# A change to a kernel

A Trainium2 kernel in raw Bass. Each change is traced through the code before it is run; then its result is given, and at the end why.

## The inputs

From the reference program:

~~~python
kernel_name = 'mk_prb_d2_jaxref_r4_2d12f4'
~~~

The reference program's inputs, by name, type and shape:

~~~text
L0_attn_x: float32 [1, 2048, 512]
L0_attn_Wqkv: float32 [512, 1536]
L0_attn_bqkv: float32 [1536]
L0_attn_Wo: float32 [512, 512]
L0_attn_bo: float32 [512]
L0_ffn_Wg: float32 [2, 512]
L0_ffn_W0a: float32 [1024, 512]
L0_ffn_b0a: float32 [1024]
L0_ffn_W0b: float32 [512, 1024]
L0_ffn_b0b: float32 [512]
L0_ffn_W1a: float32 [1024, 512]
L0_ffn_b1a: float32 [1024]
L0_ffn_W1b: float32 [512, 1024]
L0_ffn_b1b: float32 [512]
L1_attn_log_decay: float32 [16]
L1_attn_Wq: float32 [512, 512]
L1_attn_Wk: float32 [512, 512]
L1_attn_Wv: float32 [512, 512]
L1_attn_Wo: float32 [512, 512]
L1_attn_Wg1: float32 [512, 32]
L1_attn_Wg2: float32 [32, 512]
L1_attn_norm_w: float32 [512]
L1_ffn_w1: float32 [1408, 512]
L1_ffn_w2: float32 [1408, 512]
L1_ffn_w3: float32 [512, 1408]
~~~

## The kernel

This version passes the check below. Parts that the changes do not touch are left out, as marked.

~~~python
from contextlib import ExitStack
import numpy as np
import concourse.bass as bass
from concourse import mybir
F32 = mybir.dt.float32
F32R = mybir.dt.float32r
BF16 = mybir.dt.bfloat16
U32, I32 = mybir.dt.uint32, mybir.dt.int32
ALU = mybir.AluOpType
ACT = mybir.ActivationFunctionType
AX = mybir.AxisListType
P = 128
T = 2048
D = 512
KT = D // P
CH = 512
NCH = T // CH
NH = 16
HD = D // NH
HPG = P // HD
TT = CH // P
QT = T // P
# ... lines 23 to 29 left out
class Stage:
# ... lines 31 to 42 left out
    def sem(self, name):
        self.sems.append(self.nc.alloc_semaphore(f"{self.name}_{name}"))
        return self.sems[-1]
# ... lines 46 to 55 left out
        self.eng, self.sem, self.base, self.n = eng, sem, base, 0
# ... lines 57 to 67 left out
def feat(ap):
    return ap.rearrange("(k p) t -> p k t", p=P)
# ... lines 70 to 75 left out
class WeightSplit:
    def __init__(self, st, width, pieces, depth=4, stage=None):
        if stage is None:
            stage = [st.sb(f"wstage{i}", [P, width])[:] for i in range(depth)]
        self.pieces, self.stage, self.depth = pieces, stage, len(stage)
        self.loaded = [st.sem(f"w_loaded{i}") for i in range(self.depth)]
        self.hi_done = st.sem("w_hi_done")
        self.lo_done = st.sem("w_lo_done")
# ... lines 84 to 123 left out
        self.cut, self.made, self.stored = st.sem("q_cut"), st.sem("q_made"), st.sem("q_stored")
# ... lines 125 to 191 left out
def three_passes(pe, out, wh, wl, xh, xl, first, last):
    pe.matmul(out, wh, xh, start=first, stop=False)
    pe.matmul(out, wh, xl, start=False, stop=False)
    return pe.matmul(out, wl, xh, start=False, stop=last)
# ... lines 196 to 203 left out
class TokenNorm:
    LINKS = 5
    def __init__(self, st, x, xh, xl, ident, turned_out, eps, raw=None):
        self.raw = x if raw is None else raw
        self.x, self.xh, self.xl, self.ident, self.out, self.eps = x, xh, xl, ident, turned_out, eps
        self.halves = st.sb("ln_halves", [P, TT, 6])
        self.mv = [st.sb(f"ln_mv{i}", [P, TT, 2]) for i in range(2)]
        self.root, self.inv, self.tmp = (st.sb(n, [P, TT]) for n in ("ln_root", "ln_inv", "ln_tmp"))
# ... lines 212 to 251 left out
    def low(self, dve, c, k):
        dve.wait_ge(self.xh_ready, c * KT + k + 1)
        dve.tensor_tensor(self.xl[c % 2][:, k, :], self.out[:, k, :], self.xh[c % 2][:, k, :].bitcast(F32),
                          ALU.subtract).then_inc(self.xl_ready, 1)
class Early:
    def __init__(self, st):
        self.wah, self.wbh = st.sb("wah", [P, 2, KT * FH], F32R), st.sb("wbh", [P, 2, KT * FH], F32R)
# ... lines 259 to 262 left out
    def operands(t):
        return t[0:KROWS, 1, :].rearrange("p (h t) -> p h t", h=2)
# ... lines 265 to 279 left out
def normed_qkv_stage(nc, early, carried, w_d, bqk_d, bv_d, x_d, cst_d, wg_d, diff, xn_d, qh_d, ql_d, kh_d, kl_d, v_d, alibi):
    NQK, NP = 2 * KT, 2 * KT + TT
    STATS_AT, ROOT_AT, NORM_AT, GATES_AT, TURN_AT, HIGH_AT, LOW_AT = 0, 1, 2, 4, 5, 6, 7
    with Stage(nc, "qkv") as st:
# ... lines 284 to 286 left out
        ws = WeightSplit(st, D, [(w_d[k * P:(k + 1) * P, s], wh[:, k, s], wl[:, k, s]) for s, k in thirds[:2 * KT]]
# ... lines 288 to 292 left out
        xh, xl = ([t[:, 0, i * KT * CH:(i + 1) * KT * CH].rearrange("p (k t) -> p k t", k=KT) for i in range(2)]
# ... lines 294 to 300 left out
        acc = st.ps("acc", [P, 4, CH])
# ... lines 302 to 305 left out
        made, taken = st.sem("made"), st.sem("taken")
        hi_ready, lo_ready = st.sem("hi_ready"), st.sem("lo_ready")
# ... lines 308 to 314 left out
        def _(sp):
# ... lines 316 to 323 left out
            sp.dma_start(early.cst[:], cst_d).then_inc(ident_in, 16)
# ... lines 325 to 328 left out
            for c in range(NCH):
# ... lines 330 to 333 left out
                for m in range(NQK):
                    sp.wait_ge(lo_ready, c * NQK + m + 1)
# ... lines 336 to 345 left out
                sp.wait_ge(taken, (c + 1) * NP)
                sp.dma_start(rows_of(v_d, c), vb[:]).then_inc(v_stored, 16)
# ... lines 348 to 352 left out
        def _(pe):
            pe.wait_ge(ident_in, 16)
            norm.turn(pe, 0)
            for c in range(NCH):
                pe.wait_ge(norm.xl_ready, (c + 1) * KT)
                for m in range(NP):
                    n = c * NP + m
                    if c == 0 and m % KT == 0:
                        ws.wait(pe, m + KT)
                    if n >= 4:
                        pe.wait_ge(taken, n - 3)
# ... lines 364 to 373 left out
                    last.then_inc(made, 1)
# ... lines 375 to 377 left out
        def _(act):
            def xn_high(c):
                if c >= 2:
                    act.wait_ge(made, (c - 1) * NP)
# ... lines 382 to 393 left out
            for c in range(NCH):
                for m in range(NQK):
                    n = c * NQK + m
                    act.wait_ge(taken, c * NP + m + 1)
                    if n >= 4:
                        act.wait_ge(qk_stored[m % 4], n // 4 * 32)
                    act.activation(hi[:, m % 4, :], full[:, m % 4, :], ACT.Copy).then_inc(hi_ready, 1)
# ... lines 401 to 406 left out
        def _(dve):
# ... lines 408 to 411 left out
            def low(n):
                dve.wait_ge(hi_ready, n + 1)
                dve.tensor_tensor(lo[:, n % 4, :], full[:, n % 4, :], hi[:, n % 4, :].bitcast(F32),
                                  ALU.subtract).then_inc(lo_ready, 1)
            def gates(c):
                for t in range(TT):
# ... lines 418 to 421 left out
                    dve.tensor_tensor_reduce(out=product[:], in0=x[c % 2][:, t, :], in1=wg[:, 0, :], scale=1.0, scalar=0.0,
                                             op0=ALU.mult, op1=ALU.add, accum_out=diff[:, n:n + 1]).then_inc(gated, 1)
# ... lines 424 to 429 left out
            for i, t in enumerate((early.ident, early.neg_q)):
                dve.tensor_copy(t[:], early.cst[:, i, :]).then_inc(bf_ready, 1)
            dve.wait_ge(wg_in, 16)
            dve.tensor_tensor(wg[:, 0, :], wg[:, 0, :], wg[:, 1, :], ALU.subtract).then_inc(wg_ready, 1)
# ... lines 434 to 436 left out
            for c in range(NCH):
                for m in range(NP):
                    dve.wait_ge(made, c * NP + m + 1)
                    if m < NQK:
                        n = c * NQK + m
                        if n >= 4:
                            dve.wait_ge(lo_ready, n - 3)
                        dve.tensor_scalar(full[:, m % 4, :], acc[:, m % 4, :], bqk[:, m:m + 1],
                                          float(HD) ** -0.5 if m < KT else 1.0,
                                          ALU.add, ALU.mult).then_inc(taken, 1)
                        if m:
                            low(n - 1)
                    else:
# ... lines 450 to 454 left out
                        dve.tensor_tensor(vb[:, t, :], acc[:, m % 4, :], bv[:], ALU.add).then_inc(taken, 1)
# ... lines 456 to 476 left out
MAIN = [(c, kt) for c in range(NCH) for kt in range(TT * (c + 1))]
UNITS = [(t, g) for t in range(QT) for g in range(t // TT + 1)]
NS = len(MAIN)
# ... lines 480 to 485 stand in the diff
def main_span(c, kt):
    off = max(kt - TT * c, 0) * P
    return off, min(off, CH - 2 * P)
# ... lines 489 to 491 left out
def units_ahead(g):
    return min(FIRST_LEAD + 2 * g, g + LEAD, NPAIR * NS)
# ... lines 494 to 497 left out
def last_unit_of(n):
    return n // NCH * NS + CHUNK_END[n % NCH] - 1
def on_diagonal(g):
    c, kt = MAIN[g % NS]
    return kt >= TT * c
def masked_by_vector(v):
    t, g = UNITS[v % NS]
    return v >= NS and g == t // TT
class ScoreRing:
# ... lines 507 to 512 stand in the diff
                self.order.append(("places", 0))
            self.order.append(("score", g))
            self.order += [("unit", v) for v in range(units_ahead(g), units_ahead(g + 1))]
        self.banks, self.freed, user = {}, {}, {}
        for i, product in enumerate(self.order):
            pair = sorted((2 * i % RING_BANKS, (2 * i + 1) % RING_BANKS))
            self.banks[product] = pair
            self.freed[product] = [user.get(b) for b in pair]
            user.update({b: (*product, h) for h, b in enumerate(pair)})
# ... lines 522 to 526 left out
    def parts(self, ring, product):
        low, high = self.banks[product]
# ... lines 529 to 536 left out
class Router:
    PAD, PARTS, COLS = 16, 5, 3 * NT
    def __init__(self, st, rt, room, lanes, cst_d, out):
        self.rt, self.cst_d, self.out = rt, cst_d, out
        taken = [0]
# ... lines 542 to 550 left out
        self.counts = self.counts_all.rearrange("p (a b) -> p a b", a=self.PARTS)
        self.rank, self.place, self.base = take(NT), take(QT), take(1)
        self.passed = take(QT * (NT + 1)).rearrange("p (t j) -> p t j", t=QT)
# ... lines 554 to 559 stand in the diff
        self.step, self.placed = st.sem("route_step"), st.sem("route_placed")
        self.summed, self.sums_taken = st.sem("route_summed"), st.sem("route_sums_taken")
        self.joined = st.sem("route_joined")
# ... lines 563 to 575 left out
    def ranks(self, pe):
# ... lines 577 to 586 left out
    def places(self, dve):
# ... lines 588 to 591 left out
        rt, first = self.rt, self.counts[:, 0, self.PAD:]
# ... lines 593 to 614 left out
        whole = self.passed[:, :, 0:NT]
        dve.tensor_tensor(tiles, whole, by_tile(self.tile, NT), ALU.mult).then_inc(self.placed, 1)
        dve.tensor_scalar(lanes, whole, self.token[:, 0:1], None, ALU.mult).then_inc(self.placed, 1)
# ... lines 618 to 627 left out
    def join(self, dve):
        tiles, lanes, ones = (self.sums[:, i * NT:(i + 1) * NT] for i in range(3))
        dve.wait_ge(self.sums_taken, 1)
        chain = Chain(dve, self.joined, 0)
        chain.link(dve.tensor_tensor(self.empty, ones, self.dump, ALU.mult))
# ... lines 633 to 639 stand in the diff
        vs = [st.sb(f"vs{i}", [P, QT, 4 * HD]) for i in range(2)]
        probs = st.sb("probs", [P, 4, 2, CH])
        maxes = st.sb("maxes", [P, 2, QT, NCH])
# ... lines 643 to 648 left out
        ring = st.ps("ring", [P, RING_BANKS, CH])
        rg = ScoreRing()
# ... lines 651 to 653 left out
        v_in, row_in = ([st.sem(f"{n}{i}") for i in range(2)] for n in ("v_in", "row_in"))
        second_in = st.sem("second_in")
        late_in = [st.sem(f"late_in{i}") for i in range(2)]
# ... lines 657 to 669 stand in the diff
        def move_rows(eng, n, heads=(0, 1)):
            p, c = divmod(n, NCH)
            eng.wait_ge(rows_ready, n + 1)
# ... lines 673 to 676 left out
        def moved_at(n):
            made = step_of_unit(min(last_unit_of(n) + (MAX_LAG if last_unit_of(n) >= FIRST_LEAD else 0), NG - 1))
# ... lines 679 to 690 left out
        first, late, whole = slice(0, T - CH), slice(T - CH, T), slice(0, T)
        keys_ahead, keys_behind = slice(0, T // 2), slice(T // 2, T)
        @block.sync
        def _(sp):
            def store(p, c):
                n = p * NCH + c
                sp.wait_ge(copied, n + 1)
                for h in range(2):
                    o, s = (HD, 0) if h == 0 else (2 * HD, 3 * HD)
                    sp.dma_start(att_d[(p * 2 + h) * HD:(p * 2 + h + 1) * HD, c * CH:(c + 1) * CH],
# ... lines 701 to 706 stand in the diff
            move_rows(sp, 1)
            for g in range(NG):
                p, (c, kt) = g // NS, MAIN[g % NS]
                for i in range(NN):
# ... lines 711 to 716 left out
                if p and g % NS == COPY_AT and p + 1 < NPAIR:
                    sp.wait_ge(summed, p * NS)
                    keys(sp, p + 1, keys_ahead, pair_in[(p + 1) % 2])
                    keys(sp, p + 1, keys_behind, late_in[(p + 1) % 2])
                    queries(sp, p + 1, late, late_in[(p + 1) % 2])
                    load_values(sp, p + 1, v_in[(p + 1) % 2])
# ... lines 723 to 740 stand in the diff
                    pe.wait_ge(router.sums_taken, 1)
            def unit_product(v):
                p, (t, g) = v // NS, UNITS[v % NS]
                par = p % 2
                width, cover = unit_span(t, g)
                if p and v % NS == 0:
# ... lines 747 to 763 left out
            def score(g):
# ... lines 765 to 774 left out
                for h in rg.heads(("score", g)):
                    wait_freed(("score", g), h)
# ... lines 777 to 779 left out
            def sums(g):
# ... lines 781 to 784 left out
                if kt == 0 and n:
                    pe.wait_ge(copied, n)
                for h in range(2):
                    last = pe.matmul(outp[v_cols(h), off:CH], vs[p % 2][:, kt, v_cols(h)],
                                     probs[:, g % 4, h, off:CH], start=kt == 0, stop=kt == TT * (c + 1) - 1,
                                     skip_group_check=True)
                last.then_inc(summed, 1)
            for v in range(FIRST_LEAD):
# ... lines 793 to 803 stand in the diff
                        unit_product(v)
                if first:
                    sums(first - 2)
                    sums(first - 1)
# ... lines 808 to 810 left out
        def _(act):
            def copy_out(p, c):
                n = p * NCH + c
                act.wait_ge(summed, p * NS + CHUNK_END[c])
# ... lines 815 to 820 stand in the diff
                p, (c, kt) = g // NS, MAIN[g % NS]
# ... lines 822 to 827 stand in the diff
                    if on_diagonal(g):
                        act.wait_ge(masked, 2 * masks_before(g) + i + 1)
                    else:
                        act.wait_ge(scored, 2 * g + i + 1)
# ... lines 832 to 839 stand in the diff
                return table.rearrange("p (a c) -> p a c", a=1).to_broadcast([P, hs.stop - hs.start, P])
            def take(v):
                t, g = UNITS[v % NS]
                width, _ = unit_span(t, g)
                dve.wait_ge(unit_made, v + 1)
                if masked_by_vector(v):
                    for hs, banks in rg.parts(ring, ("unit", v)):
                        block = banks[:, :, width - P:width]
# ... lines 848 to 859 left out
            def finish_max(n, link):
# ... lines 861 to 870 left out
                if link == 2:
                    ins = dve.tensor_tensor(split[:, 1].bitcast(F32R), negmax[:], split[:, 0], ALU.subtract)
                if link == 3:
                    if n >= 2:
                        dve.wait_ge(row_in[n % 2], n // 2 * ROW_MOVES)
# ... lines 876 to 881 stand in the diff
                if kind == "score" and on_diagonal(n):
                    mask(n)
                if kind == "unit":
                    take(n)
                    if n - 1 in last_units and n > FIRST_LEAD:
                        finish_max(last_units[n - 1], 2)
                        finish_max(last_units[n - 1], 3)
# ... lines 889 to 894 stand in the diff
                    router.count(dve)
                if kind == "ranks":
                    router.take_ranks(dve)
                    router.places(dve)
                if kind == "places":
                    router.take_sums(dve)
                    router.join(dve)
        @block.gpsimd
        def _(pool):
            pool.memset(turned[:], 0.0).then_inc(turned_set, 1)
            for i in range(2):
                pool.memset(vs[i][:].rearrange("p t (a b) -> p t a b", b=HD)[:, :, 0:4:3, :], 1.0).then_inc(ones_set, 1)
# ... lines 907 to 912 left out
            pool.wait_ge(early.v_stored, NCH * 16)
# ... lines 914 to 919 left out
def attention_constants():
# ... lines 921 to 928 left out
    k = np.stack([np.stack([hi[h] * one, pos, lo[h] * one, pos, one, one]) for h in range(NH)])
    return cst, q.reshape(NH * 4, T), k.reshape(NH * 6, T)
class Carried:
    def __init__(self, st):
        self.h, self.l = st.sb("h", [P, KT, D], F32R), st.sb("l", [P, KT, D], F32R)
        self.dist, self.ld_f = st.sb("dist", [P, P]), st.sb("ld_f", [P, NH])
class ExpertWeights:
    def __init__(self, st, early, carried, up_d, down_d, wo_d):
# ... lines 937 to 943 stand in the diff
            return ([(d, self.wah[:, e, s], self.wal[:, e, s]) for d, s in up]
                    + [(d, self.wbh[:, e, s], self.wbl[:, e, s]) for d, s in down])
        self.first, self.second = pieces(0), pieces(1)
        self.first += [(wo_d[k * P:(k + 1) * P, :], self.woh[:, k, :], self.wol[:, k, :]) for k in range(KT)]
# ... lines 948 to 957 stand in the diff
        inv, spread = st.sb("inv", [P, CH]), st.sb("spread", [P, KT, P])
        y = st.sb("y", [P, 4, D])
        acc = st.ps("acc", [P, 4, D])
        wide = [st.ps(f"wide{i}", [P, KT, HC]) for i in range(2)]
# ... lines 962 to 996 stand in the diff
                if n + 2 < NHC:
                    load_rows(n + 2)
        @block.tensor
        def _(pe):
# ... lines 1001 to 1072 stand in the diff
                    dve.wait_ge(made, i + 1)
                    dve.tensor_tensor(y[:, i % 4, :], y[:, i % 4, :], acc[:, i % 4, :], ALU.add).then_inc(added, 1)
        @block.gpsimd
        def _(pool):
            pool.wait_ge(clamped, 1)
            for j in range(2):
                gather(pool, xg[j][:], xn_d, rt, j).then_inc(gathered, 16)
            ws.lo_all(pool)
            pool.wait_ge(gathered, 2 * 16)
def spread_heads():
    row, k, m = np.arange(P)[:, None, None] % 32, np.arange(KT)[None, :, None], np.arange(P)[None, None, :]
    return (row == k * HPG + m // HD).astype(np.float32)
def experts_stage(nc, w, rt, xg, carried, next_d, ident, ba_d, bb_d, bo_d, xn_d, x1a_d, x1_d):
    HT, WV_AT = FT // 2, range(2, 2 + 3 * KT, 3)
    with Stage(nc, "moe") as st:
# ... lines 1088 to 1096 left out
        gathered, fetched, stored = ([st.sem(f"{n}{i}") for i in range(k)]
# ... lines 1098 to 1182 left out
        def _(act):
            def x_high(j):
# ... lines 1185 to 1187 left out
                act.activation(xth[j % 2][:], xt[:], ACT.Copy).then_inc(xh_ready, 1)
# ... lines 1189 to 1193 left out
            def h_high(j, half):
# ... lines 1195 to 1197 left out
                act.activation(hth[:, half], ht[:, half], ACT.Copy).then_inc(hh_ready, 1)
# ... lines 1199 to 1203 left out
            for j in range(NT):
# ... lines 1205 to 1211 left out
                if j in WV_AT:
                    k = WV_AT.index(j)
                    act.wait_ge(wv_in, (k + 1) * 16)
                    act.activation(carried.h[:, k, :], wv_raw[:], ACT.Copy).then_inc(wv_high, 1)
        @block.vector
        def _(dve):
            def x_low(j):
                dve.wait_ge(xh_ready, j + 1)
                dve.tensor_tensor(xtl[j % 2][:], xt[:], xth[j % 2][:].bitcast(F32), ALU.subtract).then_inc(xl_ready, 1)
            def select(j):
                if j:
                    dve.wait_ge(z_ready, 2 * j)
                dve.scalar_tensor_tensor(out=bsel[:].rearrange("p a n -> p (a n)"), in0=ba[:, 0, :], scalar=rt.f0[:, j:j + 1],
                                         in1=ba[:, 1, :], op0=ALU.mult, op1=ALU.add).then_inc(selected, 1)
# ... lines 1226 to 1331 left out
class Kept:
    def __init__(self, st):
        self.up = [st.sb(f"up{i}", [P, GT, KT, P], F32R) for i in range(2)]
        self.xh, self.xl = st.sb("xh", [P, KT, CH], F32R), st.sb("xl", [P, KT, CH], F32R)
# ... lines 1336 to 1340 left out
    def spare(self, i, j):
# ... lines 1342 to 1347 left out
def glu_stage(nc, kept, w1_d, w2_d, w3_d, xh_d, xl_d, resid_d, out_d):
    LOAD = 3
    with Stage(nc, "glu") as st:
        w1, w2 = kept.up
        w3 = st.sb("w3", [P, GT, D], F32R)
        xh = [kept.xh, st.sb("xh1", [P, KT, CH], F32R)]
        xl = [kept.xl, st.sb("xl1", [P, KT, CH], F32R)]
# ... lines 1355 to 1363 left out
        hi_ready, lo_ready, downed = st.sem("hi_ready"), st.sem("lo_ready"), st.sem("downed")
        tile_made, tile_added, tile_stored = st.sem("tile_made"), st.sem("tile_added"), st.sem("tile_stored")
        added, y_ready, stored, y_free = st.sem("added"), st.sem("y_ready"), st.sem("stored"), st.sem("y_free")
# ... lines 1367 to 1477 left out
BANKS = 2
class Ring:
    READER = {"q": "act", "k": "act", "v": "act", "gk": "act", "norm": "dve", "turn": "dve", "out": "dve"}
    def __init__(self):
        order = []
# ... lines 1483 to 1495 left out
        self.order = order
        self.at = {product: i for i, product in enumerate(order)}
    def made(self, kind, c, n=0):
        return self.at[kind, c, n] + 1
    def taken(self, kind, c, n=0):
        e = self.READER[kind]
        return e, sum(self.READER[p[0]] == e for p in self.order[:self.at[kind, c, n] + 1])
    def freed(self, kind, c, n=0):
        i = self.at[kind, c, n] - BANKS
        return self.order[i] if i >= 0 else None
def lightning_stage(nc, kept, carried, up_d, cst_d, w_d, wg1_d, wg2_d, decay_p_d, norm_w_d, x_d, zh_d, zl_d, out_d):
    with Stage(nc, "lin") as st:
        NC = 3 * P + HD + KT * P + P + 1
        cst = st.sb("cst", [P, NC])
        at = np.cumsum([0, P, P, P, HD, KT * P, 1, P])
        dist, ld_f = carried.dist[:], carried.ld_f
        causal, cpos, diag, msel, spread, kpos, ident = (cst[:, a:b] for a, b in zip(at[:-1], at[1:]))
# ... lines 1513 to 1527 left out
        xh, xl = kept.xh, kept.xl
# ... lines 1529 to 1538 left out
        root, inv, tmp = gk, st.sb("inv", [P, CH]), st.sb("tmp", [P, CH])
        y, x = st.sb("y", [P, TT, D]), kept.y
        order = ("q", "k", "g1", "o")
        pieces = {n: [(w_d[n][k * P:(k + 1) * P, :], wh[n][:, k, :], wl[n][:, k, :]) for k in range(KT)] for n in names}
        pieces["g1"] = [(wg1_d[k * P:(k + 1) * P, :], g1h[:, k, :], g1l[:, k, :]) for k in range(KT)]
        ws = WeightSplit(st, D, [p for n in order for p in pieces[n]],
                         stage=[y[:, t, :] for t in range(TT)] + [
                             kd[:, g].rearrange("p t f -> p (t f)") for g in range(KT)])
        norm = TokenNorm(st, [x, x], [xh, xh], [xl, xl], ident, None, eps)
        ring, upd, o = st.ps("ring", [P, BANKS, CH]), st.ps("upd", [P, CH]), st.ps("o", [P, CH])
        wide = st.ps("wide", [P, HPG, CH])
# ... lines 1550 to 1558 left out
        made, taken = st.sem("made"), {e: st.sem(f"taken_{e}") for e in ("act", "dve")}
# ... lines 1560 to 1563 left out
        normed, hi_ready, lo_ready = st.sem("normed"), st.sem("hi_ready"), st.sem("lo_ready")
        stored, up_in = st.sem("stored"), st.sem("up_in")
        block = st.block()
        LINKS = 5
        rg = Ring()
        def bank(kind, c, n=0):
            return ring[:, rg.at[kind, c, n] % BANKS, :]
        def wait_taken(eng, kind, c, n=0):
            e, count = rg.taken(kind, c, n)
            eng.wait_ge(taken[e], count)
        def arrived(eng, kind, c, n=0):
# ... lines 1575 to 1782 left out
        def _(act):
# ... lines 1784 to 1831 left out
            for c in range(NCH):
# ... lines 1833 to 1862 left out
                for t in range(TT):
# ... lines 1864 to 1867 left out
                    act.activation(o_copy[:, n % 2].rearrange("p g c -> p (g c)"), o[:], ACT.Copy).then_inc(o_taken, 1)
# ... lines 1869 to 1874 left out
        def _(dve):
# ... lines 1876 to 1882 left out
            def normalize(c):
                dve.wait_ge(spread_made, c + 1)
                for g in range(KT):
                    dve.scalar_tensor_tensor(out=og[:, g, :], in0=og[:, g, :], scalar=nw[:, g:g + 1],
                                             in1=wide[:, g, :], op0=ALU.mult, op1=ALU.mult).then_inc(normed, 1)
                for g in range(KT):
                    dve.wait_ge(hi_ready, c * KT + g + 1)
                    dve.tensor_tensor(ogl[:, g, :], og[:, g, :], ogh[g].bitcast(F32),
                                      ALU.subtract).then_inc(lo_ready, 1)
# ... lines 1892 to 1895 left out
            def first_low_parts():
                for t in range(TT):
                    s = slice(t * P, (t + 1) * P)
                    dve.wait_ge(norm.xh_ready, t + 1)
                    dve.tensor_tensor(xl[:, :, s], wide[:, t, :].rearrange("p (k n) -> p k n", n=P),
                                      xh[:, :, s].bitcast(F32), ALU.subtract).then_inc(first_low, 1)
            def norm_low(c):
                for t in range(TT):
                    s = slice(t * P, (t + 1) * P)
                    dve.wait_ge(norm.xh_ready, c * TT + t + 1)
                    dve.tensor_tensor(xl[:, :, s], arrived(dve, "norm", c, t).rearrange("p (k n) -> p k n", n=P),
                                      xh[:, :, s].bitcast(F32), ALU.subtract).then_inc(taken["dve"], 1)
            def add_output(c, ts=range(TT)):
# ... lines 1909 to 1913 left out
                for t in ts:
                    dve.tensor_tensor(to[:, t, :], to[:, t, :], arrived(dve, "out", c, t), ALU.add
                                      ).then_inc(taken["dve"], 1)
            def decay(c, t, g):
# ... lines 1918 to 1921 left out
                dve.tensor_tensor(dec[:, g], wide[:, :, g * P:(g + 1) * P], pair_decay[:, g * HPG:(g + 1) * HPG, :],
                                  ALU.mult).then_inc(score_taken, 1)
            def advance(c, t):
# ... lines 1925 to 1928 left out
                dve.tensor_tensor(fresh[:], upd[:].rearrange("p (g f) -> p g f", f=P),
                                  diag.rearrange("p (a f) -> p a f", a=1).to_broadcast([P, KT, P]),
                                  ALU.mult).then_inc(fresh_ready, 1)
# ... lines 1932 to 1942 left out
            dve.wait_ge(expd, NH + KT + 2)
            for g in range(KT):
                s = slice(g * HPG, (g + 1) * HPG)
                dve.tensor_tensor(pair_decay[:, s, :], pair_decay[:, s, :],
                                  causal.rearrange("p (a c) -> p a c", a=1).to_broadcast([P, HPG, P]),
                                  ALU.mult).then_inc(masked, 1)
            dve.tensor_copy(k_decay[:].rearrange("p (h d) -> p h d", d=HD),
                            k_decay16[:].rearrange("p (h a) -> p h a", a=1).to_broadcast([P, NH, HD])).then_inc(masked, 1)
            dve.wait_ge(masked, KT + 1)
            for c in range(NCH):
# ... lines 1953 to 1957 left out
                for g in range(KT):
                    wait_taken(dve, "q", c, g)
                    dve.tensor_tensor(qd[:, g, :].rearrange("p (t c) -> p t c", c=P),
                                      qt[:, g, :].rearrange("p (t c) -> p t c", c=P),
                                      q_decay[:, g:g + 1, :].to_broadcast([P, TT, P]), ALU.mult).then_inc(qd_ready, 1)
# ... lines 1963 to 1969 left out
                elif c == 0:
                    ws.wait(dve)
                for g in range(KT):
                    if c and g == 0:
                        dve.wait_ge(updated, c * TT)
                    dve.tensor_tensor(kd[:, g, :, :], arrived(dve, "turn", c, g).rearrange("p (t f) -> p t f", f=P),
                                      k_decay[:, g * P:(g + 1) * P].rearrange("p (a f) -> p a f", a=1).to_broadcast([P, TT, P]),
                                      ALU.mult).then_inc(taken["dve"], 1)
# ... lines 1978 to 1987 left out
        def _(pool):
            pool.wait_ge(zeroed, 2)
            ws.lo_all(pool)
            pool.wait_ge(expd, NH + KT + 2)
            for c in range(NCH):
                for t in range(TT):
# ... lines 1994 to 1996 left out
                    pool.tensor_tensor(decayed[:], state[n % 2][:],
                                       c_decay[:].rearrange("p (g a) -> p g a", a=1).to_broadcast([P, KT, P]),
                                       ALU.mult).then_inc(decay_ready, 1)
# ... lines 2000 to 2002 left out
                    pool.tensor_tensor(og[:, :, s], o_copy[:, n % 2], sig[:, :, s], ALU.mult).then_inc(gated, 1)
# ... lines 2004 to 2011 left out
def build(nc, i, out):
# ... lines 2013 to 2015 left out
    qh_d, ql_d, kh_d, kl_d = (dram(n, [D, T]) for n in ("q_hi", "q_lo", "k_hi", "k_lo"))
    v_d, att_d, sum_d = dram("v", [T, D]), dram("att", [D, T]), dram("softmax_sums", [NH, T])
    ternary = [(i[n], dram(f"{n}_ternary", list(i[n].shape)), dram(f"{n}_sums", [P])) for n in ("w1", "w2", "w3")]
    x1a_d, x1_d, y1_d = dram("x1a", [T, D]), dram("x1", [T + NT * P, D]), dram("y1", [T, D])
    zh_d, zl_d = dram("zn_hi", [D, T]), dram("zn_lo", [D, T])
    aq_d, ak_d = dram("alibi_q_rounded", [NH * 4, T]), dram("alibi_k_rounded", [NH * 6, T])
    with Stage(nc, "carried") as cs:
        carried = Carried(cs)
        with Stage(nc, "route") as st:
            rt, early = Route(st), Early(st)
            normed_qkv_stage(nc, early, carried, i["Wqkv"], i["bqk"], i["bv"], i["x"], i["att_cst"], i["Wg"], rt.diff, xn_d,
                             qh_d, ql_d, kh_d, kl_d, v_d, ((i["alibi_q"], aq_d), (i["alibi_k"], ak_d)))
# ... lines 2028 to 2034 stand in the diff
                    experts_stage(nc, w, rt, xg, carried, (i["Wv"], i["lin_cst"], i["decay_f"]), early.cst[:, 0, :], i["ba"], i["bb"], i["bo"], xn_d, x1a_d, x1_d)
        with Stage(nc, "tail") as ts:
            kept = Kept(ts)
            ternary_d = [q for _, q, _ in ternary]
# ... lines 2039 to 2084 left out
~~~

## The check

Each version is built for the chip and then run in the instruction-level simulator with its race detector on. The run must end, and the outputs must be finite and agree with the reference within bounds. A version can fail by a data race, a semaphore race, a deadlock, NaN or inf, wrong values, a read of memory that it has not written, or a refusal by the build. The simulator fills memory that was never written with NaN and refuses most reads of bytes that still belong to an earlier tile.

## Change 1, to the kernel above

~~~diff
--- before.py
+++ after.py
@@ -480,6 +480,8 @@
 NPAIR = NH // 2
 CHUNK_END = [sum(TT * (b + 1) for b in range(c + 1)) for c in range(NCH)]
 RANKS_AT, PLACES_AT = NPAIR * NS - QT, NPAIR * NS - TT - 1
+HC, AHEAD = CH // 2, 2
+SUMS_AT, INVERT_AT, WIDE_AT = NPAIR * NS - 31, NPAIR * NS - 28, (NPAIR * NS - 26, NPAIR * NS - 20)
 LEAD, FIRST_LEAD = 28, 12
 MAX_LAG, MOVE_LAG = 1, 1
 RING_BANKS, COPY_AT, SECOND_VALUES_AT = 7, 2, 16
@@ -507,6 +509,8 @@
     def __init__(self):
         self.order = [("unit", v) for v in range(FIRST_LEAD)]
         for g in range(NPAIR * NS):
+            if g in WIDE_AT:
+                self.order.append(("wide", WIDE_AT.index(g)))
             if g == RANKS_AT:
                 self.order.append(("ranks", 0))
             if g == PLACES_AT:
@@ -554,6 +558,7 @@
         self.lanes = lanes[:, 0:QT * P // 2].bitcast(BF16).rearrange("p (t r) -> p t r", t=QT)
         self.cols = take(QT * (self.COLS + 1) // 2).bitcast(BF16).rearrange("p (t n) -> p t n", t=QT)[:, :, 0:self.COLS]
         self.sums, self.empty = take(self.COLS), take(NT)
+        self.used = taken[0]
         self.cst_in = st.sem("route_cst_in")
         self.cleared, self.counted = st.sem("route_cleared"), st.sem("route_counted")
         self.ranked, self.rank_taken = st.sem("route_ranked"), st.sem("route_rank_taken")
@@ -633,7 +638,7 @@
         chain.link(dve.tensor_tensor(self.empty, self.dump, self.empty, ALU.subtract))
         chain.link(dve.scalar_tensor_tensor(out=tiles, in0=tiles, scalar=float(P), in1=lanes, op0=ALU.mult, op1=ALU.add))
         chain.link(dve.tensor_tensor(self.rt.idx[:], tiles, self.empty, ALU.add))
-def attention_stage(nc, early, aq_d, ak_d, qh_d, ql_d, kh_d, kl_d, v_d, att_d, sum_d, rt, route_d, w, ahead, ternary):
+def attention_stage(nc, early, aq_d, ak_d, qh_d, ql_d, kh_d, kl_d, v_d, att_d, sum_d, rt, route_d, spread_d, w, ahead, ternary):
     with Stage(nc, "att") as st:
         ident, neg_q, neg_q32, neg_k = early.ident, early.neg_q, early.cst[:, 1, :], early.cst[:, 2, :]
         qs, ks = ([Early.operands(t) for t in pair] for pair in ((w.wah, w.wal), (w.wbh, w.wbl)))
@@ -657,13 +662,19 @@
         unit_made, unit_masked, unit_taken = st.sem("unit_made"), st.sem("unit_masked"), st.sem("unit_taken")
         max_step, rows_ready = st.sem("max_step"), st.sem("rows_ready")
         scored, exped, masked, summed = st.sem("scored"), st.sem("exped"), st.sem("masked"), st.sem("summed")
-        copied, stored = st.sem("copied"), [st.sem(f"stored{i}") for i in range(2)]
+        copied, stored = st.sem("copied"), w.att_stored
+        sums_in, rows_in, inverted = st.sem("sums_in"), st.sem("rows_in"), st.sem("inverted")
+        widened, scaled = st.sem("widened"), st.sem("scaled")
+        ahead_high, ahead_low = st.sem("ahead_high"), st.sem("ahead_low")
         MAX_LINKS, ROW_MOVES = 3, 2 * P // HD * 16
         NG, NN = NPAIR * NS, NPAIR * NCH
         ws = WeightSplit(st, FH, ahead, 2)
         quantizer = Quantizer(st, ternary)
         router = Router(st, rt, vs[0][:].rearrange("p t n -> p (t n)"), ws.stage[0], route_d,
                         [ring[:, rg.banks[name, 0][0], :] for name in ("ranks", "places")])
+        spare = vs[0][:].rearrange("p t n -> p (t n)")
+        inv, spread = spare[0:NH, router.used:router.used + CH], ws.stage[0][0:NH, 0:KT * P].rearrange("p (k n) -> p k n", k=KT)
+        at = ws.stage[1].rearrange("p (k t) -> p k t", k=KT)
         block = st.block()
         def v_cols(h):
             return slice(h * 2 * HD, (h + 1) * 2 * HD)
@@ -701,6 +712,8 @@
                                  att[o:o + HD, c % 2, :]).then_inc(stored[c % 2], 16)
                     sp.dma_start(sum_d[p * 2 + h:p * 2 + h + 1, c * CH:(c + 1) * CH], att[s:s + 1, c % 2, :]
                                  ).then_inc(stored[c % 2], 16)
+            def load_rows_ahead(n):
+                sp.dma_start(at, feat(att_d)[:, :, n * HC:(n + 1) * HC]).then_inc(rows_in, 16)
             sp.wait_ge(early.v_stored, NCH * 16)
             load_values(sp, 0, v_in[0])
             move_rows(sp, 0, (0,))
@@ -723,18 +736,38 @@
                 if p == NPAIR - 1 and g % NS == COPY_AT:
                     sp.wait_ge(summed, p * NS)
                     router.load(sp)
+                if g == SUMS_AT:
+                    sp.wait_ge(ws.lo_done, len(ahead))
+                    sp.wait_ge(stored[0], (NPAIR - 1) * 128 + 64)
+                    sp.dma_start(inv, sum_d[:, 0:CH]).then_inc(sums_in, 16)
+                    sp.dma_start(spread, spread_d[0:NH]).then_inc(sums_in, 16)
+                    load_rows_ahead(0)
+                if g == WIDE_AT[0] + 4:
+                    sp.wait_ge(ahead_low, 2)
+                    load_rows_ahead(1)
                 if g % NS == NS - QT and p + 2 < NPAIR:
                     sp.wait_ge(scored, 2 * (p * NS + NS - QT))
                     queries(sp, p + 2, first, pair_in[p % 2])
             store(NPAIR - 1, NCH - 1)
         @block.tensor
         def _(pe):
+            def widen(n):
+                if n == 0:
+                    pe.wait_ge(inverted, 1)
+                for h, b in enumerate(rg.banks["wide", n]):
+                    wait_freed(("wide", n), h)
+                    for i in range(2):
+                        last = pe.matmul(ring[:, b, i * HC:(i + 1) * HC], spread[:, 2 * h + i, :],
+                                         inv[:, n * HC:(n + 1) * HC], start=True, stop=True)
+                    last.then_inc(widened, 1)
             def wait_freed(product, h):
                 before = rg.freed[product][h]
                 if before and before[0] == "unit":
                     pe.wait_ge(unit_taken, before[1] + 1)
                 if before and before[0] == "score":
                     pe.wait_ge(exped, rg.score_done(*before[1:]))
+                if before and before[0] == "wide":
+                    pe.wait_ge(scaled, 2 * before[1] + before[2] + 1)
                 if before and before[0] == "ranks":
                     pe.wait_ge(router.rank_taken, 1)
                 if before and before[0] == "places":
@@ -793,11 +826,15 @@
                 unit_product(v)
             for first in range(0, NG, 2):
                 for g in (first, first + 1):
+                    if g in WIDE_AT:
+                        widen(WIDE_AT.index(g))
                     if g == RANKS_AT:
-                        wait_freed(("ranks", 0), 0)
+                        for h in range(2):
+                            wait_freed(("ranks", 0), h)
                         router.ranks(pe)
                     if g == PLACES_AT:
-                        wait_freed(("places", 0), 0)
+                        for h in range(2):
+                            wait_freed(("places", 0), h)
                         router.sum_places(pe)
                     score(g)
                     for v in range(units_ahead(g), units_ahead(g + 1)):
@@ -815,6 +852,10 @@
                 if n >= 2:
                     act.wait_ge(stored[c % 2], n // 2 * 64)
                 act.activation(att[:, c % 2, :], outp[:], ACT.Copy).then_inc(copied, 1)
+            def high_ahead(n):
+                for h in range(2):
+                    act.wait_ge(scaled, 2 * n + h + 1)
+                    act.activation(w.ath[n][:, 2 * h:2 * h + 2, :], at[:, 2 * h:2 * h + 2, :], ACT.Copy).then_inc(ahead_high, 1)
             act.activation(warm[:], ident[:, 0:1], ACT.Exp)
             move_rows(act, 0, (1,))
             for g in range(NG):
@@ -822,6 +863,8 @@
                 off, _ = main_span(c, kt)
                 if kt == COPY_AT and g > COPY_AT:
                     copy_out(*divmod(p * NCH + c - 1, NCH))
+                if g - 2 in WIDE_AT:
+                    high_ahead(WIDE_AT.index(g - 2))
                 if g >= 4:
                     act.wait_ge(summed, g - 3)
                 for i, h in enumerate(rg.heads(("score", g))):
@@ -832,8 +875,6 @@
                     act.activation(probs[:, g % 4, h, off:CH], ring[:, rg.banks["score", g][h], off:CH], ACT.Exp
                                    ).then_inc(exped, 1)
             copy_out(NPAIR - 1, NCH - 1)
-            for i in range(2):
-                act.wait_ge(stored[i], NN // 2 * 64)
         @block.vector
         def _(dve):
             def over_heads(table, hs):
@@ -876,6 +917,17 @@
                     dve.transpose(rows[n % 2][:].rearrange("p t q -> p (t q)"), turned[:]).then_inc(rows_ready, 1)
                 else:
                     ins.then_inc(max_step, 1)
+            def scale_ahead(n):
+                dve.wait_ge(rows_in, 16 * (n + 1))
+                for h, b in enumerate(rg.banks["wide", n]):
+                    dve.wait_ge(widened, 2 * n + h + 1)
+                    dve.tensor_tensor(at[:, 2 * h:2 * h + 2, :], at[:, 2 * h:2 * h + 2, :],
+                                      ring[:, b, :].rearrange("p (k t) -> p k t", k=2), ALU.mult).then_inc(scaled, 1)
+            def low_ahead(n):
+                for h in range(2):
+                    dve.wait_ge(ahead_high, 2 * n + h + 1)
+                    dve.tensor_tensor(w.atl[n][:, 2 * h:2 * h + 2, :], at[:, 2 * h:2 * h + 2, :],
+                                      w.ath[n][:, 2 * h:2 * h + 2, :].bitcast(F32), ALU.subtract).then_inc(ahead_low, 1)
             dve.wait_ge(turned_set, 1)
             last_units = {last_unit_of(n): n for n in range(NN)}
             for kind, n in rg.order:
@@ -889,6 +941,13 @@
                     if n in last_units:
                         for link in range(2 if FIRST_LEAD <= n < NG - 1 else MAX_LINKS + 1):
                             finish_max(last_units[n], link)
+                if (kind, n) == ("score", INVERT_AT):
+                    dve.wait_ge(sums_in, 32)
+                    dve.reciprocal(inv, inv).then_inc(inverted, 1)
+                if kind == "wide":
+                    scale_ahead(n)
+                if kind == "score" and n - 3 in WIDE_AT:
+                    low_ahead(WIDE_AT.index(n - 3))
                 if (kind, n) == ("score", RANKS_AT - 1):
                     dve.wait_ge(summed, (NPAIR - 1) * NS)
                     dve.wait_ge(ws.lo_done, len(ahead))
@@ -937,7 +996,11 @@
         self.wah, self.wbh = early.wah, early.wbh
         self.wal, self.wbl = (st.sb(n, [P, 2, KT * FH], F32R) for n in ("wal", "wbl"))
         self.woh, self.wol = carried.h, carried.l
+        self.att_stored = [st.sem(f"att_stored{i}") for i in range(2)]
         self.x1a_stored = [st.sem(f"x1a_stored{i}") for i in range(2)]
+        def home(i):
+            return self.wbh[:, 1, i * KT * HC:(i + 1) * KT * HC].rearrange("p (k t) -> p k t", k=KT)
+        self.ath, self.atl = [home(0), home(2)], [home(1), home(3)]
         def pieces(e):
             up = [(up_d[e][k * P:(k + 1) * P, :], slice(k * FH, (k + 1) * FH)) for k in range(KT)]
             down = [(down_d[e][f * P:(f + 1) * P, :], slice(f * D, (f + 1) * D)) for f in range(FT)]
@@ -948,10 +1011,10 @@
 def gather(pool, out, rows_d, rt, j):
     return pool.indirect_dma_start(out, None, rows_d, bass.IndirectOffsetOnAxis(ap=rt.take[:, j:j + 1], axis=0))
 def projection_stage(nc, w, rt, xg, spread_d, xn_d, x_d, att_d, sum_d, out_d):
-    HC = CH // 2
     NHC, PER = T // HC, HC // P
     QUAD = P // NCH
     HALVES = [slice(0, KT // 2), slice(KT // 2, KT)]
+    BESIDE = {0: 2, 1: 3, 3: 4, 4: 5, 5: 6, 6: 7}
     with Stage(nc, "proj") as st:
         at = [st.sb(f"at{i}", [P, KT, HC]) for i in range(2)]
         ath, atl = ([st.sb(f"{n}{i}", [P, KT, HC], F32R) for i in range(2)] for n in ("ath", "atl"))
@@ -962,35 +1025,44 @@
         ws = WeightSplit(st, FH, w.second, 3)
         at_in, x_in = ([st.sem(f"{n}{i}") for i in range(2)] for n in ("at_in", "x_in"))
         cleared, sum_in, spread_in = st.sem("cleared"), st.sem("sum_in"), st.sem("spread_in")
+        last_sum_in = st.sem("last_sum_in")
         inverted, widened, scaled = st.sem("inverted"), st.sem("widened"), st.sem("scaled")
         hi_ready, lo_ready = st.sem("hi_ready"), st.sem("lo_ready")
         made, added, stored = st.sem("made"), st.sem("added"), w.x1a_stored
         clamped, gathered = st.sem("clamped"), st.sem("gathered")
         block = st.block()
-        pieces_at = [range(n * len(w.second) // NHC, (n + 1) * len(w.second) // NHC) for n in range(NHC)]
         def half_rows(ap, n):
             return ap[n * HC:(n + 1) * HC, :].rearrange("(t p) d -> p t d", p=P)
         def y_half(n):
             return y[:, n % 2 * PER:(n % 2 + 1) * PER, :]
+        def operands(n):
+            return (w.ath[n], w.atl[n]) if n < AHEAD else (ath[n % 2], atl[n % 2])
         @block.sync
         def _(sp):
             def load_att(n):
-                if n >= 2:
-                    sp.wait_ge(lo_ready, 2 * (n - 1))
+                if n >= AHEAD + 2:
+                    sp.wait_ge(lo_ready, 2 * (n - AHEAD - 1))
                 sp.dma_start(at[n % 2][:], feat(att_d)[:, :, n * HC:(n + 1) * HC]).then_inc(at_in[n % 2], 16)
             def load_rows(n):
                 if n >= 2:
                     sp.wait_ge(stored[n % 2], n // 2 * 16)
                 sp.dma_start(y_half(n), half_rows(x_d, n)).then_inc(x_in[n % 2], 16)
+            def load_sums(c):
+                sp.dma_start(inv[c * QUAD:c * QUAD + NH, :], sum_d[:, c * CH:(c + 1) * CH]
+                             ).then_inc(sum_in if c + 1 < NCH else last_sum_in, 16)
             sp.wait_ge(cleared, 1)
-            for c in range(NCH):
-                sp.dma_start(inv[c * QUAD:c * QUAD + NH, :], sum_d[:, c * CH:(c + 1) * CH]).then_inc(sum_in, 16)
-            load_att(0)
-            load_att(1)
+            sp.wait_ge(w.att_stored[1], NPAIR * NCH // 2 * 64 - 64)
+            load_sums(1)
+            sp.wait_ge(w.att_stored[0], NPAIR * NCH // 2 * 64)
+            load_sums(2)
+            load_att(AHEAD)
+            sp.wait_ge(w.att_stored[1], NPAIR * NCH // 2 * 64)
+            load_sums(3)
+            load_att(AHEAD + 1)
             load_rows(0)
             load_rows(1)
             for n in range(NHC):
-                if n + 2 < NHC:
+                if AHEAD <= n < NHC - 2:
                     load_att(n + 2)
                 sp.wait_ge(added, (n + 1) * PER)
                 sp.dma_start(half_rows(out_d, n), y_half(n)).then_inc(stored[n % 2], 16)
@@ -1001,72 +1073,75 @@
             def widen(n):
                 c, s = n // 2, slice(n % 2 * HC, (n % 2 + 1) * HC)
                 heads = slice(c * QUAD, c * QUAD + NH)
-                if n < 2:
-                    pe.wait_ge(inverted, n + 1)
-                if n >= 2:
-                    pe.wait_ge(scaled, 2 * (n - 1))
+                pe.wait_ge(inverted, n - AHEAD + 1 if n < AHEAD + 2 else 2 if c + 1 < NCH else 3)
+                if n >= AHEAD + 2:
+                    pe.wait_ge(scaled, 2 * (n - AHEAD - 1))
                 for ks in HALVES:
                     for k in range(ks.start, ks.stop):
                         last = pe.matmul(wide[n % 2][:, k, :], spread[heads, k, :], inv[heads, s], start=True, stop=True)
                     last.then_inc(widened, 1)
-            pe.wait_ge(spread_in, 16)
-            widen(0)
             for n in range(NHC):
+                xh, xl = operands(n)
                 for t in range(PER):
                     i = n * PER + t
                     if i >= 4:
                         pe.wait_ge(added, i - 3)
                     s = slice(t * P, (t + 1) * P)
                     for k in range(KT):
-                        if t == 0 and k % 2 == 0:
-                            pe.wait_ge(lo_ready, 2 * n + k // 2 + 1)
-                        last = three_passes(pe, acc[:, i % 4, :], ath[n % 2][:, k, s], atl[n % 2][:, k, s],
+                        if n >= AHEAD and t == 0 and k % 2 == 0:
+                            pe.wait_ge(lo_ready, 2 * (n - AHEAD) + k // 2 + 1)
+                        last = three_passes(pe, acc[:, i % 4, :], xh[:, k, s], xl[:, k, s],
                                             w.woh[:, k, :], w.wol[:, k, :], k == 0, k == KT - 1)
                     last.then_inc(made, 1)
-                    if n == 0 and t == 0:
-                        widen(1)
-                if n + 2 < NHC:
+                    if n == 1 and t == 0:
+                        widen(AHEAD + 1)
+                if n == 0:
+                    pe.wait_ge(spread_in, 16)
+                    widen(AHEAD)
+                if AHEAD <= n < NHC - 2:
                     widen(n + 2)
         @block.scalar
         def _(act):
             act.dma_start(spread[:], spread_d).then_inc(spread_in, 16)
-            act.wait_ge(sum_in, NCH * 16)
-            act.wait_ge(at_in[0], 16)
             for j in range(3):
                 ws.load(act, j)
-            for n in range(NHC):
-                if n >= 2:
+            for n in range(AHEAD, NHC):
+                if n >= AHEAD + 2:
                     act.wait_ge(made, (n - 1) * PER)
                 for i, ks in enumerate(HALVES):
-                    act.wait_ge(scaled, 2 * n + i + 1)
+                    act.wait_ge(scaled, 2 * (n - AHEAD) + i + 1)
                     act.activation(ath[n % 2][:, ks, :], at[n % 2][:, ks, :], ACT.Copy).then_inc(hi_ready, 1)
-                for j in pieces_at[n]:
+                for j in range((n - AHEAD) * 2, (n - AHEAD) * 2 + 2):
+                    if j >= KT:
+                        act.wait_ge(made, AHEAD * PER)
                     ws.hi(act, j)
                     if j + 3 < len(ws.pieces):
                         ws.load(act, j + 3)
         @block.vector
         def _(dve):
             def scale(n):
-                dve.wait_ge(at_in[n % 2], (n // 2 + 1) * 16)
+                dve.wait_ge(at_in[n % 2], (n // 2) * 16)
                 for i, ks in enumerate(HALVES):
-                    dve.wait_ge(widened, 2 * n + i + 1)
+                    dve.wait_ge(widened, 2 * (n - AHEAD) + i + 1)
                     dve.tensor_tensor(at[n % 2][:, ks, :], at[n % 2][:, ks, :], wide[n % 2][:, ks, :], ALU.mult).then_inc(scaled, 1)
             def low(n):
                 for i, ks in enumerate(HALVES):
-                    dve.wait_ge(hi_ready, 2 * n + i + 1)
+                    dve.wait_ge(hi_ready, 2 * (n - AHEAD) + i + 1)
                     dve.tensor_tensor(atl[n % 2][:, ks, :], at[n % 2][:, ks, :], ath[n % 2][:, ks, :].bitcast(F32),
                                       ALU.subtract).then_inc(lo_ready, 1)
             dve.memset(inv[:], 1.0).then_inc(cleared, 1)
             dve.tensor_scalar(rt.take[:], rt.idx[:], float(T - 1), None, ALU.min).then_inc(clamped, 1)
-            dve.wait_ge(sum_in, NCH * 16)
+            early, last = slice(0, P - QUAD), slice(P - QUAD, P)
+            dve.wait_ge(sum_in, (NCH - 2) * 16)
             for i in range(2):
-                dve.reciprocal(inv[:, i * HC:(i + 1) * HC], inv[:, i * HC:(i + 1) * HC]).then_inc(inverted, 1)
-            scale(0)
-            low(0)
+                dve.reciprocal(inv[early, i * HC:(i + 1) * HC], inv[early, i * HC:(i + 1) * HC]).then_inc(inverted, 1)
             for n in range(NHC):
-                if n + 1 < NHC:
-                    scale(n + 1)
-                    low(n + 1)
+                if n == 2:
+                    dve.wait_ge(last_sum_in, 16)
+                    dve.reciprocal(inv[last, :], inv[last, :]).then_inc(inverted, 1)
+                if n in BESIDE:
+                    scale(BESIDE[n])
+                    low(BESIDE[n])
                 dve.wait_ge(x_in[n % 2], (n // 2 + 1) * 16)
                 for t in range(PER):
                     i = n * PER + t
@@ -2028,7 +2103,7 @@
             with Stage(nc, "moew") as wst:
                 w = ExpertWeights(wst, early, carried, (i["W0a"], i["W1a"]), (i["W0b"], i["W1b"]), i["L0_Wo"])
                 attention_stage(nc, early, aq_d, ak_d, qh_d, ql_d, kh_d, kl_d, v_d, att_d, sum_d,
-                                rt, i["route_cst"], w, w.first, ternary)
+                                rt, i["route_cst"], i["spread_heads"], w, w.first, ternary)
                 with Stage(nc, "rows") as xst:
                     xg = [xst.sb(f"xg{n}", [P, D]) for n in range(2)]
                     projection_stage(nc, w, rt, xg, i["spread_heads"], xn_d, i["x"], att_d, sum_d, x1a_d)
~~~

### Trace

1. Hunks in order.
 - Constants HC=256, AHEAD=2; with NPAIR=8, NS=40, NG=320: SUMS_AT=289, INVERT_AT=292, WIDE_AT=(294, 300), RANKS_AT=304, PLACES_AT=315.
 - ScoreRing gains two "wide" products.
 - Router records `used`.
 - Attention: `stored` becomes `w.att_stored`; six semaphores; `inv` in vs[0], `spread` in ws.stage[0], `at` in ws.stage[1].
 - SP loads sums, spread and rows. PE gets `widen` and waits on both halves for ranks and places. ACT gets `high_ahead` and loses its final stored waits. DVE gets the reciprocal, `scale_ahead`, `low_ahead`.
 - ExpertWeights: ath/atl in wbh[:, 1].
 - Projection: halves 0 and 1 come ready; sums, widening, scaling and splitting start at half 2; pieces run two per half.
 - build passes spread.

2. Sizes. `at` needs 4*256 = 1024 floats of a stage row FH wide. `home(3)` ends at 4096 = KT*FH when FH=1024. Then w.second has KT + 8 = 12 pieces, and `range((n - AHEAD) * 2, ...)` for n=2..7 covers 0..11 exactly. `lanes[:, 0:QT * P // 2]` is also 1024 wide, so FH=1024 is consistent.

3. Does `inv` in vs[0] hit live bytes? vs[0] serves even pairs; pair 6 is the last. SP at g=282 executes `sp.wait_ge(summed, p * NS)` (280) before `router.load`, and the load at 289 follows on SP. The columns start at `router.used`, set after sums and empty. The room is 16*128=2048 columns; some takes are left out, so the sum cannot be formed.

4. Does `spread` in ws.stage[0] hit router lanes? Lanes are written in `places`, at "ranks", before score 304 in DVE order. DVE has earlier passed `dve.wait_ge(widened, 2 * n + h + 1)` up to 4 for wide 1, so PE has finished with spread. The stage's former use as weight staging ends at `sp.wait_ge(ws.lo_done, len(ahead))`. Safe.

5. Sum and row availability. Each store adds 64; stored[0] after (7,0) is 7*128+64=960, the awaited value. Store (7,2) is issued only later by SP, so no other increment can meet it. copy_out(7,0) is on ACT at g=286. The line that calls `store` is left out; it has to precede the check at 289.

6. Are ath/atl free? `ks` for parity 0 is wbh[0:KROWS, 1]. Pair 7 has parity 1, thus wbl. The key loads stop at p+1=7. Pair 6 units and scores precede the scores already consumed by ACT when it writes at g=296. The first weights write wbh[:, 0] only. No overlap in time.

7. Deadlock at 289..302. DVE stops after score 292 for `sums_in` 32. By then it has masked the chunk 1 diagonal (288..291), and units_ahead(292)=320, so every unit is already taken. SP's load needs `ws.lo_done` and ACT at 286. PE widen(0), before score 294, waits inverted 1; ACT at 296 waits scaled 1 and 2, given by DVE at "wide" 0. DVE at score 297 waits ahead_high 1 and 2 from ACT at 296. SP at 298 waits ahead_low 2 and then loads half 1; DVE at wide 1 waits rows_in 32. ACT at 302 takes scaled 3 and 4. ACT's copy_out(7,1) at 294 needs summed 292, issued by PE after score 293 and before widen(0). Nothing waits backwards.

8. Does the second load of `at` race? `ahead_low` 2 follows DVE's reads, which follow ACT's through ahead_high. Closed by `sp.wait_ge(ahead_low, 2)`.

9. Ring banks. A wide product takes a pair; `wait_freed` runs for each half, and successors wait `scaled, 2 * before[1] + before[2] + 1`. Each bank receives two 256-column matmuls with start=True; the Trainium skill's PSUM page says a second start clears bits and not data, and nothing accumulates here. With the two-half wait for ranks, `rank_taken` vouches for the second bank too. Operands are K=16 from partition 0 on both sides; legal.

10. Projection, PE against DVE. n=0: matmuls into acc 0 and 1, then widen(2) (inverted 1). DVE n=0: scale(2) on at_in[0]>=16, widened 1 and 2; low(2). PE n=1 t=0, then widen(3) (inverted 2); DVE n=1 does scale(3). PE n=2 waits lo_ready 1 and 2, then widen(4) on scaled 2. DVE n=3 scale(4) needs widened 5 and 6, produced after PE n=2, whose acc reuse needs added 2 only. Last: widen(7) follows PE n=5 with scaled 8 and inverted 3; DVE n=6 does scale(7), and PE n=7 waits lo_ready 11. Inverted 3 is made at DVE n=2 before widen(6). No cycle.

11. `load_att(4)` waits lo_ready 2, at_in[0] reaches 32, and scale(4) waits (4//2)*16=32. sum_in collects c=1,2, total 32 = (NCH-2)*16; c=3 has its own semaphore. The early reciprocal covers partitions 0..95, the late DMA 96..111: disjoint. Partitions 0..31 hold the memset 1.0 and are not used.

12. Does ws.hi overwrite ath/atl? Pieces j>=4 go to wbh[:, 1]; `act.wait_ge(made, AHEAD * PER)` = 4 means halves 0 and 1 are consumed. Closed.

13. att_stored in projection: value 960 on [1] is (7,1); store (7,3) cannot start before ACT's `n // 2 * 64` = 960 for n=31. Then 1024 on both. DRAM reads of chunks 1, 2 and 3 follow these waits on SP.

14. The removed ACT waits also kept the `att` tile alive until the last store had read it. Which projection write can land there early? Without waiting: xg gathers at 0-4 KiB of the stage base, inv near 28-30, spread 30-32, weight stages from 40 KiB; `y` at 32-40 KiB is loaded only after all att_stored waits. In attention, vs and probs fill 0-32 KiB and maxes 0.5 KiB. `att` lies among the omitted lines after that, before the weight staging, beside small tiles, so a place under `y` is likely but not printed. The at loads on SP follow both final waits for half 3 but half 2 precedes att_stored[1]=1024; at[0] lies at 4-8 KiB, over vs.

15. Forecast: no printed line gives a fault. The riskiest access is a projection write over `att` while store (7,3) still reads it; for the likely overlap it is closed by `sp.wait_ge(w.att_stored[1], NPAIR * NCH // 2 * 64)` ahead of load_rows. The residual is that placement, the hidden store position and router room. A pass is the expected result; a data race on `att` is the next most likely.

Verdict before the run: it passes the check (chance of passing: 75 in 100).

### Result

The version passed the check. It also gave the right result on a Trainium2 chip.

## Why change 1 passed

A near version failed with a data race:

~~~text
RaceCondition: Single-core race (core 0)
READ(softmax_sums) without proper synchronization with prior op WRITE(softmax_sums) that updates moew_att_stored0 to 992, but this READ only waited on moew_att_stored0 >= 960. Both are SDMA packets (numbered per (queue, engine) ring, over the whole run, in the order their producers registered them): prior is packets on HWDGE queue of SP (qSPDynamicHW) engines 0 (#597 on engine 0); current is packets on HWDGE queue of SP (qSPDynamicHW) engines 0,1,2,3,4,5,6,7,8,9,10,11,12,13,14,15 (#605 on engine 0): the two DMAs spray these bytes over their engines differently (or the simulator does not know w [cut]
[cut]
~~~

From that version to this one (the hunks that bear on the fault; 3 others are left out):

~~~diff
--- before.py
+++ after.py
@@ -1048,11 +1049,13 @@
                 sp.dma_start(y_half(n), half_rows(x_d, n)).then_inc(x_in[n % 2], 16)
             def load_sums(c):
-                sp.dma_start(inv[c * QUAD:c * QUAD + NH, :], sum_d[:, c * CH:(c + 1) * CH]).then_inc(sum_in, 16)
+                sp.dma_start(inv[c * QUAD:c * QUAD + NH, :], sum_d[:, c * CH:(c + 1) * CH]
+                             ).then_inc(sum_in if c + 1 < NCH else last_sum_in, 16)
             sp.wait_ge(cleared, 1)
+            sp.wait_ge(w.att_stored[1], NPAIR * NCH // 2 * 64 - 64)
             load_sums(1)
+            sp.wait_ge(w.att_stored[0], NPAIR * NCH // 2 * 64)
             load_sums(2)
             load_att(AHEAD)
-            for i in range(2):
-                sp.wait_ge(w.att_stored[i], NPAIR * NCH // 2 * 64)
+            sp.wait_ge(w.att_stored[1], NPAIR * NCH // 2 * 64)
             load_sums(3)
             load_att(AHEAD + 1)
~~~

The change could most easily have broken at the DRAM hand-over of `softmax_sums`. Attention no longer drains its stores before the projection, so SP reads `sum_d` while late stores may still be in flight.

Each store adds 64 to one `att_stored` semaphore, in the order rows, sums, rows, sums. After store (7,0), semaphore 0 is at 960. Store (7,2) then takes it to 976, 992, 1008 and 1024, so the 992 in the message is the sums write of its first head.

In the near version SP issued `load_sums(2)` before its final waits. The highest wait behind it on semaphore 0 was the 960 at `SUMS_AT`, which is the bound the message prints.

This version puts `sp.wait_ge(w.att_stored[0], NPAIR * NCH // 2 * 64)`, that is 1024, before `load_sums(2)`. It also puts 960 on semaphore 1 before `load_sums(1)`; the 1024 on it before `load_sums(3)` was already in the near version.

The deciding rule is on the Trainium skill's DMA page: a DMA that reads what an earlier one wrote must wait for that one's completion semaphore, and sharing SP's queue does not order the two. The message agrees.

The trace in hindsight. The forecast was right. One count in step 1 is wrong: attention gains seven semaphores (`sums_in`, `rows_in`, `inverted`, `widened`, `scaled`, `ahead_high`, `ahead_low`), not six, which changes nothing else. Step 13 decided it, with step 5: 960 on semaphore 1 is store (7,1), 1024 on both covers (7,2) and (7,3), and each chunk's read follows its wait. A recount gives 15*64 = 960 and 16*64 = 1024, as written.

Step 13 closed the real risk, although step 15 named the `att` overlap as the riskiest access. Step 14's place for `att` and step 3's room after `router.used` rest on left-out lines; step 5's `store` call does too. The pass settles these doubts for the simulator, and the right chip result agrees without proving an order.

To carry over. When a stage's final drain is replaced by waits in the next stage, match each DRAM read to the store that wrote those bytes and check that the awaited count is that store's full total, even when both DMAs issue from the same queue.
